# A change to a kernel

A Trainium2 kernel in raw Bass. Each change is traced through the code before it is run; then its result is given, and at the end why.

## The kernel

This version passes the check below. Parts that the changes do not touch are left out, as marked.

~~~python
from contextlib import ExitStack
import numpy as np
import concourse.bass as bass
from concourse import mybir
F32 = mybir.dt.float32
F32R = mybir.dt.float32r
BF16 = mybir.dt.bfloat16
ALU = mybir.AluOpType
ACT = mybir.ActivationFunctionType
AX = mybir.AxisListType
P = 128
BATCH, SEQ, EMB = 2, 2048, 256
TOK = BATCH * SEQ
TILES = TOK // P
SBLK = TOK // 512
KC = EMB // P
HEADS, DH = 16, 16
GRP = 4
# ... lines 19 to 21 left out
EXPERTS, INNER, TAPS, RH = 8, 512, 4, 128
CCH = INNER // P
EPS = 1e-5
SCORE_SCALE = float(DH) ** -0.5
NEG = -1e30
SPLIT_Q = (0, 0, 0, 1, 1, 2)
SPLIT_K = (0, 1, 2, 0, 1, 0)
QK_ROWS = DH * len(SPLIT_Q)
MAX_ROWS = 3 * GRP
S_ROWS = QK_ROWS + MAX_ROWS
# ... lines 32 to 37 left out
class Chain:
    def __init__(self, eng, sem, base=0):
        self.eng, self.sem, self.base, self.n = eng, sem, base, 0
    def __call__(self, ins):
        ins.then_inc(self.sem, 1)
        self.n += 1
        self.eng.wait_ge(self.sem, self.base + self.n)
# ... lines 45 to 50 left out
class Norm:
    def __init__(self, env, name, sb, ps, used=None, per=1, outputs=None):
        sem = env["sem"]
        self.used, self.per = used, per
        self.env, self.res, self.outputs = env, env["res"], outputs
# ... lines 56 to 58 left out
        self.eps, self.nhalf, self.threehalf, self.power = (sb("n_" + n, [P, 4]) for n in ("eps", "nhalf", "threehalf", "power"))
# ... lines 60 to 63 left out
        self.ps_t = ps("ps_t", [P, KC, 512])
# ... lines 65 to 67 left out
        self.high_done_s, self.low_done_s, self.set_s = sem(name + "_high"), sem(name + "_low"), sem(name + "_set")
# ... lines 69 to 73 left out
        for buf, value in ((self.eps, EPS), (self.nhalf, -0.5), (self.threehalf, 1.5), (self.power, -0.5)):
            pool.memset(buf[:], value).then_inc(self.set_s, 1)
        pool.wait_ge(self.set_s, 4)
    def root_of(self, pool, i, j):
        link = Chain(pool, self.root_chain_s, i * 6)
# ... lines 79 to 86 left out
        pool.tensor_tensor(self.rstd[:, j], y, sq, ALU.mult).then_inc(self.root_done_s, 1)
    def norm(self, dve, i, j):
        link = Chain(dve, self.var_chain_s, i * 6)
        st = self.stats[:, j]
        for t in range(4):
            ins = dve.bn_stats(st[:, t], self.res[:, i * 4 + t, :])
        link(ins)
        even, odd = st[:, :, 1], st[:, :, 4]
        mean, var, tmp = self.mean[:, j], self.var[:, j], self.tmp[:, j]
        link(dve.tensor_tensor(mean, even, odd, ALU.add))
        link(dve.tensor_scalar(mean, mean, 0.5, None, ALU.mult))
        link(dve.tensor_tensor(tmp, even, odd, ALU.subtract))
        link(dve.scalar_tensor_tensor(out=tmp, in0=tmp, scalar=0.25, in1=tmp, op0=ALU.mult, op1=ALU.mult))
        link(dve.tensor_tensor(var, st[:, :, 2], st[:, :, 5], ALU.add))
        dve.scalar_tensor_tensor(out=var, in0=var, scalar=1.0 / EMB, in1=tmp, op0=ALU.mult, op1=ALU.add)\
           .then_inc(self.var_ready_s, 1)
    def apply(self, dve, i, j):
        dve.wait_ge(self.root_done_s, i + 1)
        dve.wait_ge(self.transposed_s, i + 1)
        for t in range(4):
# ... lines 107 to 112 stand in the diff
        for c in range(KC):
            for t in range(4):
                ins = pe.transpose(self.ps_t[:, c, t * P:(t + 1) * P], self.xn[:, j, t, c * P:(c + 1) * P],
                                   self.env["ident"][:])
        ins.then_inc(self.transposed_s, 1)
    def high(self, act, i, j):
# ... lines 119 to 121 left out
        act.activation(self.hi(i, j), self.ps_t[:], ACT.Copy).then_inc(self.high_done_s, 1)
    def low(self, dve, i, j):
        dve.wait_ge(self.high_done_s, i + 1)
        dve.tensor_tensor(self.lo(i, j), self.ps_t[:], self.hi(i, j).bitcast(F32), ALU.subtract)\
# ... lines 126 to 132 stand in the diff
        def ps(name, shape):
            return ctx.enter_context(nc.psum_tensor("pj_" + name, shape, F32))
# ... lines 135 to 172 stand in the diff
                act.wait_ge(loaded_w, 48)
                act.activation(w_hi[:], w_raw[:], ACT.Copy).then_inc(w_hi_done, 1)
                norm.high(act, 0, 0)
                def step(i, p, left):
                    if left > 0:
                        norm.high(act, i + 1, 1 - p)
                    act.wait_ge(stored[p], (i - p) * 32 + 64)
                    for j in range(4):
                        act.wait_ge(projected, i * 6 + j + 1 + 12)
                        act.activation(part[:, p, j, 0], ps_p[:, j], ACT.Copy).then_inc(first_done, 1)
                    for j in range(2):
                        act.wait_ge(projected, i * 6 + j + 5 + 12)
                        act.activation(v_all[:, bass.ds(i * 4 + 2 * j, 2), :, :].rearrange("p a h d -> p (a h d)"),
                                       ps_p[:, 4 + j], ACT.Copy).then_inc(v_done, 1)
                    for j in range(4):
                        act.wait_ge(rest_done, i * 4 + j + 1 + 4)
                        act.activation(part[:, p, j, 1], rest[:, j], ACT.Copy).then_inc(mid_done, 1)
                pipeline(act, step)
            @block.gpsimd
            def _(pool):
                pool.sem_inc(low_done, 4)
                norm.constants(pool)
                for i in range(3):
                    norm.root_of(pool, i, i % 2)
                def step(i, p, left):
                    if left > 2:
                        norm.root_of(pool, i + 3, 1 - p)
                    for j in range(4):
                        pool.wait_ge(mid_done, i * 4 + j + 1)
                        pool.tensor_tensor(part[:, p, j, 2], rest[:, j], part[:, p, j, 1], ALU.subtract)\
                            .then_inc(low_done, 1)
                pipeline(pool, step)
# ... lines 205 to 219 stand in the diff
                    if left > 0:
                        norm.low(dve, i + 1, 1 - p)
                    for j in range(4):
                        dve.wait_ge(first_done, i * 4 + j + 1)
                        dve.wait_ge(low_done, i * 4 + j + 1)
                        dve.tensor_tensor(rest[:, j], ps_p[:, j], part[:, p, j, 0], ALU.subtract).then_inc(rest_done, 1)
# ... lines 226 to 231 stand in the diff
                pe.sem_inc(norm.low_done_s, 1)
                pe.sem_inc(projected, 12)
                pe.wait_ge(loaded_c, env["const_dmas"] * 16)
                norm.turn(pe, 0, 0)
                pe.wait_ge(w_lo_done, 1)
                def step(i, p, left):
# ... lines 238 to 251 left out
                    for j in range(2):
                        pe.wait_ge(v_done, i * 2 + j + 1)
                        for t in range(2):
                            n = 0
                            tok = slice((2 * j + t) * P, (2 * j + t + 1) * P)
                            for c in range(KC):
                                for a, b in ((hi, w_hi), (lo, w_hi), (hi, w_lo)):
                                    ins = pe.matmul(ps_p[:, 4 + j, t * EMB:(t + 1) * EMB], a[:, c, tok], b[:, 2, c],
                                                    start=(n == 0), stop=(n == 3 * KC - 1))
# ... lines 261 to 266 stand in the diff
def max_stream():
    out = []
    for b, q in attention_blocks():
        block = [("max", b, q, qt, pair, ch) for qt in range(4) for pair in range(GRP // 2) for ch in range(q + 1)]
# ... lines 271 to 273 left out
    out, wait = [], 0
    for step, last in steps_of_max:
# ... lines 276 to 297 left out
    order = []
    for x, (b, q, u) in enumerate(tiles):
        mine = ahead[x]
        cut = 1
# ... lines 302 to 312 left out
def phase_attention(nc, env, qk_parts, max_rows):
    with ExitStack() as ctx:
        def sb(name, shape, dt=F32):
            return ctx.enter_context(nc.sbuf_tensor("at_" + name, shape, dt))
# ... lines 317 to 324 stand in the diff
        mx = sb("mx", [P, 4, GRP, QBLK])
        nm = sb("nm", [P, 4, GRP])
        nm_r = sb("nm_r", [P, 4, GRP])
# ... lines 328 to 334 left out
        prologue, order = attention_prologue(), attention_order()
        kinds = [o[0] for o in order]
        n_score, n_value, n_block = kinds.count("score"), kinds.count("value"), BATCH * QBLK
        SLOT_KINDS = ("max", "lift", "turn")
        n_pro = sum(o[0] in SLOT_KINDS for o in prologue)
# ... lines 340 to 346 stand in the diff
        slot_made, slot_read = sem("at_slot_made"), sem("at_slot_read")
        nm_ready, lift_chain = sem("at_nm_ready"), sem("at_lift_chain")
# ... lines 349 to 354 left out
        def item_end(b, g):
            return g * n_value - (BATCH - 1 - b) * (n_value // BATCH)
        with nc.Block() as block:
            @block.sync
# ... lines 359 to 378 stand in the diff
                for b in range(BATCH):
                    pool.memset(vb[b][:, :, :, DH:], 1.0).then_inc(v_ones, 1)
                for g in steps(pool, NGRP):
                    for b in range(BATCH):
                        if not first(g):
                            pool.wait_ge(valued, item_end(b, g))
                        for t in range(KTILES):
                            ins = pool.tensor_copy(vb[b][:, t, :, 0:DH], v_all[:, b * KTILES + t, bass.ts(g, GRP), :])
                        ins.then_inc(v_copied[b], 1)
            @block.tensor
            def _(pe):
                pe.wait_ge(rows_set, BATCH * 16)
                def max_step(step, slot, g, ahead):
                    _, b, q, qt, pair, ch = step
                    if (qt, pair, ch) == (0, 0, 0) and q == 0:
                        pe.wait_ge(qk_loaded[b], (g + 1 + ahead) * QK_DMAS * 16)
                    diag = ch == q
# ... lines 396 to 413 left out
                for step in prologue:
# ... lines 415 to 417 left out
                        max_step(step, k % 2, 0, 0)
                    elif step[0] == "lift":
                        lift(k % 2, n_lift)
                        n_lift += 1
                    k += step[0] in SLOT_KINDS
                with pe.Fori(0, NGRP) as g:
                    s = k = v = n_lift = n_turn = 0
                    for step in order:
                        kind, b, q = step[:3]
                        if kind in SLOT_KINDS:
# ... lines 428 to 443 left out
                        elif kind == "value":
                            u = step[3]
                            if u == 0 and q == 0:
                                pe.wait_ge(v_copied[b], g + 1)
                                pe.wait_ge(v_ones, BATCH)
# ... lines 449 to 470 left out
            def _(act):
                with act.Fori(0, NGRP) as g:
                    s = n = k = 0
                    turn_slot = 0
                    for step in order:
                        kind, b, q = step[:3]
                        if kind == "score":
# ... lines 478 to 483 left out
                            act.activation(probs[:, unit % 2, h, 0:width], ps_s[:, s % S_BANKS, 0:width], ACT.Exp,
                                           scale=SCORE_SCALE).then_inc(exped, 1)
# ... lines 486 to 496 left out
            def _(dve):
                def max_step(step, slot, made):
                    _, b, q, qt, pair, ch = step
# ... lines 500 to 528 left out
                with dve.Fori(0, NGRP) as g:
                    k = n_lift = n_turn = 0
                    for step in order:
                        kind, b, q = step[:3]
                        made = g * n_slot + n_pro + k
# ... lines 534 to 540 left out
                        elif kind == "turn":
                            dve.wait_ge(slot_made, made + 1)
# ... lines 543 to 549 left out
                            dve.tensor_tensor(r, r, gain[:].rearrange("p t h d -> p t (h d)"), ALU.add)\
                                .then_inc(slot_read, 1)
                            n_turn += 1
# ... lines 553 to 559 stand in the diff
        def ps(n, shape):
# ... lines 561 to 583 stand in the diff
                        sp.wait_ge(added, s + 1 + 1)
                        sp.dma_start(ov[:, bass.ts(s, 4), :], res[:, bass.ts(s, 4), :]).then_inc(stored, 16)
                    sp.wait_ge(stored, SBLK * 16)
            @block.scalar
            def _(act):
# ... lines 589 to 595 stand in the diff
                        norm.high(act, i + 1, 1 - p)
                pipeline(act, step)
            @block.gpsimd
            def _(pool):
                norm.constants(pool)
                for i in range(3):
                    norm.root_of(pool, i, i % 2)
                def step(i, p, left):
                    if left > 2:
                        norm.root_of(pool, i + 3, 1 - p)
                pipeline(pool, step)
# ... lines 607 to 632 stand in the diff
                    if left > 1:
                        norm.apply(dve, i + 2, p)
# ... lines 635 to 638 left out
                    dve.wait_ge(made, i + 1 + 2)
                    r = res[:, bass.ds(i * 4, 4), :]
                    dve.scalar_tensor_tensor(out=r, in0=ps_f[:], scalar=scale[:, 0:1], in1=r,
                                             op0=ALU.mult, op1=ALU.add).then_inc(added, 1)
                pipeline(dve, step)
            @block.tensor
            def _(pe):
# ... lines 646 to 664 stand in the diff
                    norm.wait_parts(pe, i)
                    pe.wait_ge(added, i + 1)
                    for t in range(4):
                        n = 0
                        for c in range(KC):
                            for a in (norm.xt_hi, norm.xt_lo):
                                ins = pe.matmul(ps_f[:, t], a[:, p, c, t * P:(t + 1) * P], w_tern[:, c],
                                                start=(n == 0), stop=(n == 2 * KC - 1))
# ... lines 673 to 679 stand in the diff
        def ps(n, shape):
            return ctx.enter_context(nc.psum_tensor("rt_" + n, shape, F32))
        def sem(n):
            return env["sem"]("rt_" + n)
        ident, res, ht_hi, ht_lo = env["ident"], env["res"], env["ht_hi"], env["ht_lo"]
        norm = Norm(env, "rt_n", sb, ps, outputs=(ht_hi, ht_lo))
        w1_raw = sb("w1_raw", [P, KC, RH])
        w1_hi = sb("w1_hi", [P, KC, RH], F32R)
        w1_lo = sb("w1_lo", [P, KC, RH], F32R)
        w2 = sb("w2", [P, EXPERTS])
        res_cur = sb("res_cur", [P, 2, 4, EMB])
# ... lines 691 to 693 left out
        idx = sb("idx", [P, TILES, EXPERTS])
        cand = sb("cand", [P, TILES, EXPERTS])
# ... lines 696 to 702 stand in the diff
        ps_c = ps("ps_c", [P, 2, P])
        loaded, w1_hi_done, w1_lo_done = sem("loaded"), sem("w1_hi"), sem("w1_lo")
        hidden, silu_done, logit = sem("hidden"), sem("silu"), sem("logit")
# ... lines 706 to 767 stand in the diff
                    if left > 2:
# ... lines 769 to 772 left out
                dve.wait_ge(logit, SBLK + 2)
                dve.wait_ge(idx_done, 1)
# ... lines 775 to 785 left out
                dve.tensor_tensor(cand[:], lg[:], wide(m1), ALU.subtract).then_inc(shifted, 1)
# ... lines 787 to 800 left out
            def _(pe):
# ... lines 802 to 807 left out
                def step(i, p, left):
# ... lines 809 to 820 left out
                    pe.wait_ge(moved, i + 1)
# ... lines 822 to 825 left out
                    ins.then_inc(turned, 1)
# ... lines 827 to 837 left out
def phase_mixture(nc, env, win_t, conv_w, conv_b, wout_t, comb_t, keep_hist):
    with ExitStack() as ctx:
        def sb(n, shape, dt=F32):
            return ctx.enter_context(nc.sbuf_tensor("mx_" + n, shape, dt))
        def ps(n, shape):
            return ctx.enter_context(nc.psum_tensor("mx_" + n, shape, F32))
# ... lines 844 to 856 stand in the diff
        comb = sb("comb", [P, 2, 512])
# ... lines 858 to 863 left out
        part = sb("part", [P, KC, 512])
        ps_x, ps_z = ps("ps_x", [P, 2, 512]), ps("ps_z", [P, 2, 512])
        ps_o = ps("ps_o", [P, 2, KC, 512])
        def w_in(buf, par, c, col):
            at = c * 2 * INNER + col
            return buf[:, par, at:at + P]
# ... lines 870 to 877 stand in the diff
        hist_done, weighted, added = sem("hist"), sem("weighted"), sem("added")
        CH_E = SBLK * CCH
# ... lines 880 to 887 left out
        with nc.Block() as block:
            @block.sync
            def _(sp):
# ... lines 891 to 911 stand in the diff
            @block.tensor
            def _(pe):
                pe.sem_inc(o_made, ACT_BUFS)
                def gated_in(par, e, s, j, n, c):
                    k = n * CCH + c
                    if s is not None and c == 0:
                        pe.wait_ge(w_lo_done, (e + 1) * CCH)
                    tok = bass.ds(s * 512, 512)
                    for out, made, freed, col in ((ps_x, x_made, x_copied, INNER), (ps_z, z_made, gated, 0)):
# ... lines 921 to 927 left out
                        ins.then_inc(made, 1)
# ... lines 929 to 949 left out
            @block.scalar
            def _(act):
# ... lines 952 to 959 stand in the diff
                    act.wait_ge(lo_done, k + 1)
                    act.activation(act_x[:, c % 2], conv[:, c % 2], ACT.Silu).then_inc(silu_done, 1)
                def cut(n, c):
# ... lines 963 to 965 left out
                    act.activation(act_hi[:, c], act_x[:, c % 2], ACT.Copy).then_inc(hi_done, 1)
                with act.Fori(0, EXPERTS // 2) as pair:
                    for par, e, s, j, n, prev in walk(act, pair):
                        for c in range(CCH):
# ... lines 970 to 972 left out
                            act.activation(xin[:, c, HIST:], ps_x[:, c % 2], ACT.Copy).then_inc(x_copied, 1)
# ... lines 974 to 980 left out
                            if isinstance(s, int) and s == 1:
                                if c == 0:
                                    act.wait_ge(w_loaded, (e + 2) * 32)
# ... lines 984 to 990 left out
                    last = (pair + 1) * 2 * SBLK - 1
# ... lines 992 to 995 left out
            def _(dve):
# ... lines 997 to 1029 left out
                with dve.Fori(0, EXPERTS // 2) as pair:
                    for par, e, s, j, n, prev in walk(dve, pair):
                        for c in range(CCH):
# ... lines 1033 to 1037 left out
                            if c == CCH - 1 and prev is not None:
                                dve.wait_ge(comb_loaded[1 - j], (n + j) * 8)
                                weigh(1 - j, n - 1)
                    last = (pair + 1) * 2 * SBLK - 1
                    multiply(last, CCH - 1)
                    dve.wait_ge(comb_loaded[1], (last + 1) * 8)
                    weigh(1, last)
            @block.gpsimd
            def _(pool):
                pool.sem_inc(lo_done, 2)
                pool.sem_inc(added, 1)
                def cut_weights(e, par, piece):
                    at = slice(piece * PIECE, (piece + 1) * PIECE)
                    pool.wait_ge(w_hi_done, e * CCH + piece + 1)
                    pool.tensor_tensor(w_lo[:, par, at], w_raw[:, at], w_hi[:, par, at].bitcast(F32), ALU.subtract)\
                        .then_inc(w_lo_done, 1)
                def low(n, c):
                    k = n * CCH + c
                    pool.wait_ge(hi_done, k + 1)
                    pool.tensor_tensor(act_lo[:, c], act_x[:, c % 2], act_hi[:, c].bitcast(F32), ALU.subtract)\
                        .then_inc(lo_done, 1)
                def accumulate(s, n):
# ... lines 1060 to 1067 stand in the diff
                            if isinstance(s, int) and s == 1:
                                cut_weights(e + 1, 1 - par, c)
# ... lines 1070 to 1078 left out
                    last = (pair + 1) * 2 * SBLK - 1
# ... lines 1080 to 1082 left out
def transformer(nc, x, wq_t, wk_t, wv_t, win_t, conv_w, conv_b, wout_t, w1_t, w2_t, wf_t,
                identity, identity_b, mask_q, mask_k, max_rows, ones, keep_hist, out):
    qk_parts = nc.dram_tensor("qk_parts", [2, 3, EMB, TOK], BF16, kind="Internal").ap()
    comb_t = nc.dram_tensor("comb_t", [TILES, EXPERTS, P], F32, kind="Internal").ap()
    with ExitStack() as ctx:
        def keep(name, shape, dt=F32):
            return ctx.enter_context(nc.sbuf_tensor("sb_" + name, shape, dt))
        env = {"sem": lambda name: ctx.enter_context(nc.semaphore(name))}
        consts = {"ident": (identity, F32, P), "ones": (ones, F32, P), "identb": (identity_b, BF16, P),
                  "mask_q": (mask_q, BF16, P), "mask_k": (mask_k, BF16, P)}
        for name, (_, dt, n) in consts.items():
# ... lines 1094 to 1116 stand in the diff
    import concourse.bacc as bacc
    from concourse.bass_utils import run_bass_kernel_spmd
# ... lines 1119 to 1146 left out
~~~

## The check

Each version is built for the chip and then run in the instruction-level simulator with its race detector on. The run must end, and the outputs must be finite and agree with the reference within bounds. A version can fail by a data race, a semaphore race, a deadlock, NaN or inf, wrong values, a read of memory that it has not written, or a refusal by the build. The simulator fills memory that was never written with NaN and refuses most reads of bytes that still belong to an earlier tile. The race detector takes semaphore waits and drains, with what follows from them, as order. Queue order serves between TensorE's matmuls and transposes, except in the row-tile case below; on another engine it does not order a compute instruction's write after an earlier compute instruction's read, whatever the distance. It also counts as data races, when nothing orders them, two engines on one PSUM bank and 32-partition quadrant, reads included; two matmuls from different row tiles of one tiling mode into one bank and quadrant; and two Pool instructions in which different Q7 cores both read or both write the same 16 partitions, the cores being counted from each operand's start partition. A wait on an engine's compute instruction covers its earlier compute instructions. Most reads of SBUF or PSUM bytes last written under another tensor's name are refused, padding included.

## Change 1, to the kernel above

~~~diff
--- before.py
+++ after.py
@@ -107,6 +107,15 @@
             ins = dve.tensor_scalar(self.xn[:, j, t], self.res[:, i * 4 + t, :], self.mean[:, j, t:t + 1],
                                     self.rstd[:, j, t:t + 1], ALU.subtract, ALU.mult)
         ins.then_inc(self.normed_s, 1)
+    def begin(self, dve, ready):
+        for i in range(2):
+            ready(i)
+            self.norm(dve, i, i)
+        self.apply(dve, 0, 0)
+        ready(2)
+        self.norm(dve, 2, 0)
+        self.apply(dve, 1, 1)
+        self.low(dve, 0, 0)
     def turn(self, pe, i, j):
         pe.wait_ge(self.normed_s, i + 1)
         pe.wait_ge(self.low_done_s, i + 1)
@@ -126,7 +135,13 @@
            .then_inc(self.low_done_s, 1)
     def wait_parts(self, pe, i):
         pe.wait_ge(self.low_done_s, i + 1 + 1)
-def phase_project(nc, env, x, wq_t, wk_t, wv_t, qk_parts):
+def load_qk(sp, env, qk_parts, b, g):
+    for t, (buf, split) in enumerate(((env["q"][b], SPLIT_Q), (env["k"][b], SPLIT_K))):
+        for r, p in enumerate(split):
+            src = qk_parts[t, p, bass.ts(g, GRP * DH), b * SEQ:(b + 1) * SEQ]
+            sp.dma_start(buf[DH * r:DH * (r + 1)], src.rearrange("(j d) t -> d j t", d=DH))\
+              .then_inc(env["qk_loaded"][b], 16)
+def phase_project(nc, env, consts, x, wq_t, wk_t, wv_t, wf_t, qk_parts):
     with ExitStack() as ctx:
         def sb(name, shape, dt=F32):
             return ctx.enter_context(nc.sbuf_tensor("pj_" + name, shape, dt))
@@ -135,38 +150,50 @@
         def sem(name):
             return env["sem"]("pj_" + name)
         res, v_all = env["res"], env["v_all"]
+        part = sb("part", [P, 2, 4, 3, 512], BF16)
         w_raw = sb("w_raw", [P, 3, KC, EMB])
         w_hi = sb("w_hi", [P, 3, KC, EMB], F32R)
         w_lo = sb("w_lo", [P, 3, KC, EMB], F32R)
-        part = sb("part", [P, 2, 4, 3, 512], BF16)
         rest = sb("rest", [P, 4, 512])
         ps_p = ps("ps_p", [P, 6, 512])
+        f_raw, below = sb("f_raw", [P, KC, EMB]), sb("below", [P, KC, EMB])
+        absum, abcopy, half, nhalf = (sb(n, [P, 1]) for n in ("absum", "abcopy", "half", "neg_half"))
+        w_tern, scale = env["w_tern"], env["scale"]
         loaded_x = [sem("loaded_x0"), sem("loaded_x1"), sem("loaded_x_rest")]
         loaded_w, loaded_c = sem("loaded_w"), env["const_loaded"]
         w_hi_done, w_lo_done = sem("w_hi"), sem("w_lo")
         projected, first_done, rest_done, mid_done, low_done = (
             sem("projected"), sem("first"), sem("rest"), sem("mid"), sem("low"))
         norm = Norm(env, "pj_n", sb, ps, projected, 6)
-        v_done, stored = sem("v_done"), [sem("stored0"), sem("stored1")]
+        v_done, stored = sem("v_done"), env["stored"]
+        f_loaded, f_summed, f_total, f_chain = sem("f_loaded"), sem("f_summed"), sem("f_total"), sem("f_chain")
         with nc.Block() as block:
             @block.sync
             def _(sp):
                 for j in range(2):
                     sp.sem_inc(stored[j], 64)
                 xv = x.rearrange("b (n p) d -> p (b n) d", p=P)
-                for s in range(SBLK):
+                def load_x(s):
                     sp.dma_start(res[:, 4 * s:4 * s + 4, :], xv[:, 4 * s:4 * s + 4, :]).then_inc(loaded_x[min(s, 2)], 16)
-                    if s < 3:
-                        w = (wq_t, wk_t, wv_t)[s]
-                        sp.dma_start(w_raw[:, s], w.rearrange("(c p) n -> p c n", p=P)).then_inc(loaded_w, 16)
+                load_x(0)
+                for s, w in enumerate((wq_t, wk_t, wv_t)):
+                    sp.dma_start(w_raw[:, s], w.rearrange("(c p) n -> p c n", p=P)).then_inc(loaded_w, 16)
+                load_x(1)
+                for name, (src, _, _) in consts.items():
+                    sp.dma_start(env[name][:], src).then_inc(env["const_loaded"], 16)
+                for s in range(2, SBLK):
+                    load_x(s)
+                sp.dma_start(f_raw[:], wf_t.rearrange("(c p) n -> p c n", p=P)).then_inc(f_loaded, 16)
                 def step(i, p, left):
                     for j in range(4):
                         dst = qk_parts[j // 2, :, (j % 2) * P:(j % 2 + 1) * P, bass.ds(i * 512, 512)]
                         sp.wait_ge(low_done, i * 4 + j + 1 + 4)
                         sp.dma_start(dst.rearrange("a p t -> p a t"), part[:, p, j]).then_inc(stored[p], 16)
+                    if left == SBLK // 2 - 2:
+                        for j in range(2):
+                            sp.wait_ge(stored[j], (i + 1) * 32 + 64)
+                        load_qk(sp, env, qk_parts, 0, 0)
                 pipeline(sp, step)
-                for j in range(2):
-                    sp.wait_ge(stored[j], (SBLK // 2 + 1) * 64)
             @block.scalar
             def _(act):
                 act.sem_inc(v_done, 2)
@@ -205,15 +232,12 @@
             @block.vector
             def _(dve):
                 dve.sem_inc(rest_done, 4)
-                for i in range(2):
-                    dve.wait_ge(loaded_x[i], 16)
-                    norm.norm(dve, i, i)
-                    norm.apply(dve, i, i)
-                dve.wait_ge(loaded_x[2], 16 * (SBLK - 2))
-                norm.norm(dve, 2, 0)
-                dve.wait_ge(w_hi_done, 1)
-                dve.tensor_tensor(w_lo[:], w_raw[:], w_hi[:].bitcast(F32), ALU.subtract).then_inc(w_lo_done, 1)
-                norm.low(dve, 0, 0)
+                def ready(i):
+                    dve.wait_ge(loaded_x[i], 16 if i < 2 else 16 * (SBLK - 2))
+                    if i == 2:
+                        dve.wait_ge(w_hi_done, 1)
+                        dve.tensor_tensor(w_lo[:], w_raw[:], w_hi[:].bitcast(F32), ALU.subtract).then_inc(w_lo_done, 1)
+                norm.begin(dve, ready)
                 def step(i, p, left):
                     if left > 1:
                         norm.apply(dve, i + 2, p)
@@ -226,6 +250,17 @@
                         if j == 1 and left > 2:
                             norm.norm(dve, i + 3, 1 - p)
                 pipeline(dve, step)
+                link = Chain(dve, f_chain)
+                dve.wait_ge(f_loaded, 16)
+                link(dve.tensor_reduce(absum[:], f_raw[:], AX.XY, ALU.add, apply_absolute_value=True))
+                dve.tensor_copy(abcopy[:], absum[:]).then_inc(f_summed, 1)
+                dve.wait_ge(f_total, 1)
+                link(dve.tensor_scalar(scale[:], norm.ps_t[:, 0, 0:1], 1.0 / (EMB * EMB), EPS, ALU.mult, ALU.max))
+                link(dve.tensor_scalar(half[:], scale[:], 0.5, None, ALU.mult))
+                link(dve.tensor_scalar(nhalf[:], scale[:], -0.5, None, ALU.mult))
+                link(dve.tensor_scalar(below[:], f_raw[:], nhalf[:, 0:1], None, ALU.is_lt))
+                dve.scalar_tensor_tensor(out=w_tern[:], in0=f_raw[:], scalar=half[:, 0:1], in1=below[:],
+                                         op0=ALU.is_gt, op1=ALU.subtract)
             @block.tensor
             def _(pe):
                 pe.sem_inc(norm.transposed_s, 2)
@@ -261,6 +296,9 @@
                                     n += 1
                         ins.then_inc(projected, 1)
                 pipeline(pe, step)
+                pe.wait_ge(norm.low_done_s, SBLK + 1)
+                pe.wait_ge(f_summed, 1)
+                pe.matmul(norm.ps_t[:, 0, 0:1], env["ones"][:], abcopy[:], start=True, stop=True).then_inc(f_total, 1)
 LEAD = 18
 def attention_blocks():
     return [(b, q) for b in range(BATCH) for q in range(QBLK)]
@@ -317,8 +355,9 @@
         sem = env["sem"]
         ident, identb, mask_q, mask_k = env["ident"], env["identb"], env["mask_q"], env["mask_k"]
         res, v_all = env["res"], env["v_all"]
-        kb = [sb(f"k{b}", [S_ROWS, GRP, SEQ], BF16) for b in range(BATCH)]
-        qb = [sb(f"q{b}", [S_ROWS, GRP, SEQ], BF16) for b in range(BATCH)]
+        env["k"].append(sb("k1", [S_ROWS, GRP, SEQ], BF16))
+        env["q"].append(sb("q1", [S_ROWS, GRP, SEQ], BF16))
+        kb, qb = env["k"], env["q"]
         vb = [sb(f"v{b}", [P, KTILES, GRP, 32]) for b in range(BATCH)]
         probs = sb("probs", [P, 2, GRP, 512])
         o_t = sb("o_t", [P, 512])
@@ -340,7 +379,7 @@
         pro_lifts = sum(o[0] == "lift" for o in prologue)
         n_slot = sum(k in SLOT_KINDS for k in kinds)
         assert n_pro % 2 == 0 and n_slot % 2 == 0 and n_score % GRP == 0 and n_value % 2 == 0
-        qk_loaded = [sem(f"at_qk_loaded{b}") for b in range(BATCH)]
+        qk_loaded = env["qk_loaded"]
         v_copied = [sem(f"at_v_copied{b}") for b in range(BATCH)]
         rows_set, v_ones = sem("at_rows_set"), sem("at_v_ones")
         scored, exped, valued = sem("at_scored"), sem("at_exped"), sem("at_valued")
@@ -359,20 +398,15 @@
             def _(sp):
                 for b in range(BATCH):
                     sp.dma_start(kb[b][QK_ROWS:S_ROWS], max_rows).then_inc(rows_set, 16)
-                def load(b, g):
-                    for t, (buf, split) in enumerate(((qb[b], SPLIT_Q), (kb[b], SPLIT_K))):
-                        for r, p in enumerate(split):
-                            src = qk_parts[t, p, bass.ts(g, GRP * DH), b * SEQ:(b + 1) * SEQ]
-                            sp.dma_start(buf[DH * r:DH * (r + 1)], src.rearrange("(j d) t -> d j t", d=DH))\
-                              .then_inc(qk_loaded[b], 16)
-                load(0, 0)
-                load(1, 0)
+                for j in range(2):
+                    sp.wait_ge(env["stored"][j], (SBLK // 2 + 1) * 64)
+                load_qk(sp, env, qk_parts, 1, 0)
                 with sp.Fori(1, NGRP) as g:
                     for b in range(BATCH):
                         sp.wait_ge(valued, item_end(b, g))
-                        load(b, g)
+                        load_qk(sp, env, qk_parts, b, g)
                 sp.wait_ge(valued, item_end(0, NGRP))
-                load(0, 0)
+                load_qk(sp, env, qk_parts, 0, 0)
                 sp.wait_ge(qk_loaded[0], (NGRP + 1) * QK_DMAS * 16)
             @block.gpsimd
             def _(pool):
@@ -553,7 +587,7 @@
                         k += kind in SLOT_KINDS
 def transposed_block(res, s):
     return res[:, bass.ts(s, 4), :].rearrange("p t d -> p (t d)").rearrange("p (c q) -> p c q", c=KC)
-def phase_ffn(nc, env, name, w_t, untranspose, out=None):
+def phase_ffn(nc, env, name, untranspose, out=None):
     with ExitStack() as ctx:
         def sb(n, shape, dt=F32):
             return ctx.enter_context(nc.sbuf_tensor(f"{name}_{n}", shape, dt))
@@ -561,23 +595,15 @@
             return ctx.enter_context(nc.psum_tensor(f"{name}_{n}", shape, F32))
         def sem(n):
             return env["sem"](f"{name}_{n}")
-        ident, ones, res = env["ident"], env["ones"], env["res"]
-        w_raw = sb("w_raw", [P, KC, EMB])
-        w_tern = sb("w_tern", [P, KC, EMB], F32R)
-        below = sb("below", [P, KC, EMB])
-        absum = sb("absum", [P, 1])
-        scale, half, nhalf = sb("scale", [P, 1]), sb("half", [P, 1]), sb("nhalf", [P, 1])
+        ident, res, w_tern, scale = env["ident"], env["res"], env["w_tern"], env["scale"]
         ps_f = ps("ps_f", [P, 4, EMB])
-        ps_w = ps("ps_w", [P, 512])
-        ps_a = ps("ps_a", [P, 4, EMB])
-        loaded, summed, total, tern = sem("loaded"), sem("summed"), sem("total"), sem("tern")
-        made, added, chain = sem("made"), sem("added"), sem("chain")
+        ps_a = ps("ps_a", [P, 2, 4, EMB])
+        made, added = sem("made"), sem("added")
         turned, joined, stored = sem("turned"), sem("joined"), sem("stored")
         norm = Norm(env, name + "_n", sb, ps, made)
         with nc.Block() as block:
             @block.sync
             def _(sp):
-                sp.dma_start(w_raw[:], w_t.rearrange("(c p) n -> p c n", p=P)).then_inc(loaded, 16)
                 if out is not None:
                     ov = out.rearrange("b (n p) d -> p (b n) d", p=P)
                     with sp.Fori(0, SBLK) as s:
@@ -589,7 +615,7 @@
                 if untranspose:
                     for s in range(SBLK):
                         act.wait_ge(turned, s + 1)
-                        act.activation(res[:, 4 * s:4 * s + 4, :], ps_a[:], ACT.Copy).then_inc(joined, 1)
+                        act.activation(res[:, 4 * s:4 * s + 4, :], ps_a[:, s % 2], ACT.Copy).then_inc(joined, 1)
                 norm.high(act, 0, 0)
                 def step(i, p, left):
                     if left > 0:
@@ -607,26 +633,10 @@
             @block.vector
             def _(dve):
                 dve.sem_inc(added, 1)
-                link = Chain(dve, chain)
-                dve.wait_ge(loaded, 16)
-                link(dve.tensor_reduce(absum[:], w_raw[:], AX.XY, ALU.add, apply_absolute_value=True))
-                dve.tensor_copy(half[:], absum[:]).then_inc(summed, 1)
-                for i in range(2):
+                def ready(i):
                     if untranspose:
                         dve.wait_ge(joined, i + 1)
-                    norm.norm(dve, i, i)
-                    norm.apply(dve, i, i)
-                if untranspose:
-                    dve.wait_ge(joined, 3)
-                norm.norm(dve, 2, 0)
-                dve.wait_ge(total, 1)
-                link(dve.tensor_scalar(scale[:], ps_w[:, 0:1], 1.0 / (EMB * EMB), EPS, ALU.mult, ALU.max))
-                link(dve.tensor_scalar(half[:], scale[:], 0.5, None, ALU.mult))
-                link(dve.tensor_scalar(nhalf[:], scale[:], -0.5, None, ALU.mult))
-                link(dve.tensor_scalar(below[:], w_raw[:], nhalf[:, 0:1], None, ALU.is_lt))
-                dve.scalar_tensor_tensor(out=w_tern[:], in0=w_raw[:], scalar=half[:, 0:1], in1=below[:],
-                                         op0=ALU.is_gt, op1=ALU.subtract).then_inc(tern, 1)
-                norm.low(dve, 0, 0)
+                norm.begin(dve, ready)
                 if untranspose:
                     dve.wait_ge(joined, SBLK)
                 def step(i, p, left):
@@ -646,19 +656,16 @@
                 pe.sem_inc(norm.transposed_s, 2)
                 pe.sem_inc(norm.low_done_s, 1)
                 pe.sem_inc(made, 2)
-                pe.wait_ge(summed, 1)
-                pe.matmul(ps_w[:, 0:1], ones[:], half[:], start=True, stop=True).then_inc(total, 1)
                 if untranspose:
                     for s in range(SBLK):
-                        if s:
-                            pe.wait_ge(joined, s)
+                        if s > 1:
+                            pe.wait_ge(joined, s - 1)
                         for t in range(4):
                             for c in range(KC):
-                                ins = pe.transpose(ps_a[:, t, c * P:(c + 1) * P],
+                                ins = pe.transpose(ps_a[:, s % 2, t, c * P:(c + 1) * P],
                                                    transposed_block(res, s)[:, c, t * P:(t + 1) * P], ident[:])
                         ins.then_inc(turned, 1)
                 norm.turn(pe, 0, 0)
-                pe.wait_ge(tern, 1)
                 def step(i, p, left):
                     if left > 0:
                         norm.turn(pe, i + 1, 1 - p)
@@ -673,7 +680,14 @@
                                 n += 1
                     ins.then_inc(made, 1)
                 pipeline(pe, step)
-def phase_router(nc, env, w1_t, w2_t, comb_t):
+WIN, WOUT = KC * 2 * INNER, CCH * EMB
+def load_weights(sp, env, win_t, wout_t, e):
+    w_raw = env["w_raw"]
+    sp.dma_start(w_raw[:, 0:WIN].rearrange("p (c n) -> p c n", c=KC),
+                 win_t[bass.ds(e, 1)].rearrange("a (c p) n -> p (a c) n", p=P)).then_inc(env["w_loaded"], 16)
+    sp.dma_start(w_raw[:, WIN:].rearrange("p (c n) -> p c n", c=CCH),
+                 wout_t[bass.ds(e, 1)].rearrange("a (c p) n -> p (a c) n", p=P)).then_inc(env["w_loaded"], 16)
+def phase_router(nc, env, w1_t, w2_t, win_t, wout_t):
     with ExitStack() as ctx:
         def sb(n, shape, dt=F32):
             return ctx.enter_context(nc.sbuf_tensor("rt_" + n, shape, dt))
@@ -696,7 +710,7 @@
         pick1 = sb("pick1", [P, TILES, EXPERTS])
         pick2 = sb("pick2", [P, TILES, EXPERTS])
         m1, m2 = sb("m1", [P, TILES]), sb("m2", [P, TILES])
-        comb_tt = sb("comb_tt", [P, 2, P])
+        comb_tt = env["comb_tt"]
         ps_r = ps("ps_r", [P, 512])
         ps_l = ps("ps_l", [P, TILES, EXPERTS])
         ps_b = ps("ps_b", [P, KC, 512])
@@ -706,62 +720,64 @@
         shifted, exp_done, comb_done, comb_turned, comb_copied = (
             sem("shifted"), sem("exp"), sem("comb"), sem("comb_turned"), sem("comb_copied"))
         moved, turned, kept = sem("moved"), sem("turned"), sem("kept")
-        chain, stored, idx_done = sem("chain"), sem("stored"), sem("idx")
+        chain, idx_done = sem("chain"), sem("idx")
         with nc.Block() as block:
             @block.sync
             def _(sp):
                 sp.dma_start(w1_raw[:], w1_t.rearrange("(c p) n -> p c n", p=P)).then_inc(loaded, 16)
                 sp.dma_start(w2[:], w2_t).then_inc(loaded, 16)
-                sp.wait_ge(comb_copied, 1)
-                for half in range(2):
-                    dst = comb_t[half * 16:(half + 1) * 16].rearrange("a e t -> (a e) t")
-                    sp.dma_start(dst, comb_tt[:, half]).then_inc(stored, 16)
-                sp.wait_ge(stored, 32)
+                load_weights(sp, env, win_t, wout_t, 0)
             @block.gpsimd
             def _(pool):
                 pool.iota(idx[:], pattern=[[0, TILES], [1, EXPERTS]], base=0, channel_multiplier=0,
                           allow_small_or_imprecise_dtypes=True).then_inc(idx_done, 1)
                 norm.constants(pool)
-                def move(i, p):
-                    pool.wait_ge(turned, i + 1)
-                    pool.tensor_copy(res_cur[:, p], res[:, bass.ds(i * 4, 4), :]).then_inc(moved, 1)
-                move(0, 0)
                 for i in range(3):
                     norm.root_of(pool, i, i % 2)
                 def step(i, p, left):
                     if left > 2:
                         norm.root_of(pool, i + 3, 1 - p)
-                    if left > 0:
-                        move(i + 1, 1 - p)
                 pipeline(pool, step)
+                pool.wait_ge(env["w_hi_done"], CCH)
+                pool.tensor_tensor(env["w_lo"][:, 0], env["w_raw"][:], env["w_hi"][:, 0].bitcast(F32), ALU.subtract)\
+                    .then_inc(env["w_lo_done"], CCH)
             @block.scalar
             def _(act):
                 act.sem_inc(silu_done, 1)
                 act.sem_inc(kept, 1)
                 act.wait_ge(loaded, 32)
                 act.activation(w1_hi[:], w1_raw[:], ACT.Copy).then_inc(w1_hi_done, 1)
+                def move(i, p):
+                    src = res[:].rearrange("p t d -> p (t d)")[:, bass.ds(i * (4 * EMB), 4 * EMB)]
+                    act.activation(res_cur[:, p].rearrange("p t d -> p (t d)"), src, ACT.Copy).then_inc(moved, 1)
+                act.wait_ge(turned, 2)
+                move(0, 0)
                 norm.high(act, 0, 0)
                 def step(i, p, left):
                     if left > 0:
                         norm.high(act, i + 1, 1 - p)
                     act.wait_ge(hidden, i + 1)
                     act.wait_ge(logit, i + 1)
+                    act.wait_ge(turned, i + 2)
                     act.activation(rh[:, p], ps_r[:], ACT.Silu).then_inc(silu_done, 1)
+                    if left > 0:
+                        move(i + 1, 1 - p)
                     act.wait_ge(turned, i + 1 + 2)
                     act.activation(transposed_block(res, i), ps_b[:], ACT.Copy).then_inc(kept, 1)
                 pipeline(act, step)
+                act.wait_ge(env["w_loaded"], 32)
+                act.activation(env["w_hi"][:, 0], env["w_raw"][:], ACT.Copy).then_inc(env["w_hi_done"], CCH)
                 act.wait_ge(shifted, 1)
                 act.activation(ex[:], cand[:], ACT.Exp).then_inc(exp_done, 1)
             @block.vector
             def _(dve):
                 link = Chain(dve, chain)
-                for i in range(2):
-                    norm.norm(dve, i, i)
-                    norm.apply(dve, i, i)
-                norm.norm(dve, 2, 0)
-                dve.wait_ge(w1_hi_done, 1)
-                dve.tensor_tensor(w1_lo[:], w1_raw[:], w1_hi[:].bitcast(F32), ALU.subtract).then_inc(w1_lo_done, 1)
-                norm.low(dve, 0, 0)
+                def ready(i):
+                    if i == 2:
+                        dve.wait_ge(w1_hi_done, 1)
+                        dve.tensor_tensor(w1_lo[:], w1_raw[:], w1_hi[:].bitcast(F32), ALU.subtract)\
+                            .then_inc(w1_lo_done, 1)
+                norm.begin(dve, ready)
                 def step(i, p, left):
                     if left > 1:
                         norm.apply(dve, i + 2, p)
@@ -844,13 +860,10 @@
         def sem(n):
             return env["sem"]("mx_" + n)
         res, ht_hi, ht_lo = env["res"], env["ht_hi"], env["ht_lo"]
-        WIN, WOUT = KC * 2 * INNER, CCH * EMB
         PIECE = (WIN + WOUT) // CCH
         HIST = TAPS - 1
         ACT_BUFS = 4
-        w_raw = sb("w_raw", [P, WIN + WOUT])
-        w_hi = sb("w_hi", [P, 2, WIN + WOUT], F32R)
-        w_lo = sb("w_lo", [P, 2, WIN + WOUT], F32R)
+        w_raw, w_hi, w_lo = env["w_raw"], env["w_hi"], env["w_lo"]
         cw = sb("cw", [P, EXPERTS, CCH, TAPS])
         cb = sb("cb", [P, EXPERTS, CCH])
         keep = sb("keep", [P, SBLK])
@@ -870,8 +883,9 @@
         def w_out(buf, par, ch, half):
             at = WIN + ch * EMB + half * P
             return buf[:, par, at:at + P]
-        w_loaded, c_loaded, comb_loaded = sem("w_loaded"), sem("c_loaded"), [sem("comb_loaded0"), sem("comb_loaded1")]
-        w_hi_done, w_lo_done, hist_zero = sem("w_hi"), sem("w_lo"), sem("hist_zero")
+        w_loaded, w_hi_done, w_lo_done = env["w_loaded"], env["w_hi_done"], env["w_lo_done"]
+        c_loaded, comb_stored, comb_loaded = sem("c_loaded"), sem("comb_stored"), [sem("comb_loaded0"), sem("comb_loaded1")]
+        hist_zero = sem("hist_zero")
         x_made, z_made, o_made = sem("x_made"), sem("z_made"), sem("o_made")
         x_copied, gated, silu_done, hi_done = sem("x_copied"), sem("gated"), sem("silu"), sem("hi")
         tap, mul_done, lo_done = sem("tap"), sem("mul"), sem("lo")
@@ -891,21 +905,19 @@
                 sp.dma_start(cw[:], conv_w).then_inc(c_loaded, 16)
                 sp.dma_start(cb[:], conv_b).then_inc(c_loaded, 16)
                 sp.dma_start(keep[:], keep_hist).then_inc(c_loaded, 16)
-                def load_weights(e):
-                    sp.dma_start(w_raw[:, 0:WIN].rearrange("p (c n) -> p c n", c=KC),
-                                 win_t[bass.ds(e, 1)].rearrange("a (c p) n -> p (a c) n", p=P)).then_inc(w_loaded, 16)
-                    sp.dma_start(w_raw[:, WIN:].rearrange("p (c n) -> p c n", c=CCH),
-                                 wout_t[bass.ds(e, 1)].rearrange("a (c p) n -> p (a c) n", p=P)).then_inc(w_loaded, 16)
+                for half in range(2):
+                    dst = comb_t[half * 16:(half + 1) * 16].rearrange("a e t -> (a e) t")
+                    sp.dma_start(dst, env["comb_tt"][:, half]).then_inc(comb_stored, 16)
+                sp.wait_ge(comb_stored, 32)
                 def turn(pair, last):
                     for par, e, s, j, n, prev in walk(sp, pair):
                         if isinstance(s, int) and s == 0:
                             sp.wait_ge(w_lo_done, (e + 1) * CCH)
-                            load_weights(EXPERTS - 1 if last and par else e + 1)
+                            load_weights(sp, env, win_t, wout_t, EXPERTS - 1 if last and par else e + 1)
                         sp.wait_ge(weighted, n + 1)
                         src = comb_t[bass.ds(s * 4, 4), bass.ds(e, 1), :].rearrange("a e t -> e a t")
                         sp.dma_start(comb[:, j].rearrange("p (a t) -> p a t", a=4), src.to_broadcast([P, 4, P]))\
                           .then_inc(comb_loaded[j], 16)
-                load_weights(0)
                 with sp.Fori(0, EXPERTS // 2 - 1) as pair:
                     turn(pair, False)
                 turn(EXPERTS // 2 - 1, True)
@@ -952,8 +964,6 @@
                 act.sem_inc(x_copied, 2)
                 act.sem_inc(gated, 2)
                 act.sem_inc(silu_done, 2)
-                act.wait_ge(w_loaded, 32)
-                act.activation(w_hi[:, 0], w_raw[:], ACT.Copy).then_inc(w_hi_done, CCH)
                 def silu(n, c):
                     k = n * CCH + c
                     act.wait_ge(tap, (k + 1) * TAPS)
@@ -1060,8 +1070,6 @@
                     pool.wait_ge(weighted, n + 1 + 2)
                     r = res[:, bass.ds(s * 4, 4), :].rearrange("p t d -> p (t d)")
                     pool.tensor_tensor(r, r, part[:].rearrange("p c q -> p (c q)"), ALU.add).then_inc(added, 1)
-                for piece in range(CCH):
-                    cut_weights(0, 0, piece)
                 with pool.Fori(0, EXPERTS // 2) as pair:
                     for par, e, s, j, n, prev in walk(pool, pair):
                         for c in range(CCH):
@@ -1094,23 +1102,28 @@
             env[name] = keep(name, [P, n], dt)
         env["res"] = keep("res", [P, TILES, EMB])
         env["const_loaded"], env["const_dmas"] = env["sem"]("const_loaded"), len(consts)
-        with nc.Block() as block:
-            @block.sync
-            def _(sp):
-                for name, (src, _, _) in consts.items():
-                    sp.dma_start(env[name][:], src).then_inc(env["const_loaded"], 16)
-                sp.wait_ge(env["const_loaded"], len(consts) * 16)
+        env["w_tern"], env["scale"] = keep("w_tern", [P, KC, EMB], F32R), keep("scale", [P, 1])
         with ExitStack() as attention:
             env["v_all"] = attention.enter_context(nc.sbuf_tensor("v_all", [P, TILES, HEADS, DH], F32))
-            phase_project(nc, env, x, wq_t, wk_t, wv_t, qk_parts)
+            for name in ("k", "q"):
+                env[name] = [attention.enter_context(nc.sbuf_tensor(f"at_{name}0", [S_ROWS, GRP, SEQ], BF16))]
+            env["qk_loaded"] = [env["sem"](f"qk_loaded{b}") for b in range(BATCH)]
+            env["stored"] = [env["sem"](f"qk_stored{j}") for j in range(2)]
+            phase_project(nc, env, consts, x, wq_t, wk_t, wv_t, wf_t, qk_parts)
             phase_attention(nc, env, qk_parts, max_rows)
-        phase_ffn(nc, env, "f1", wf_t, False)
+        phase_ffn(nc, env, "f1", False)
         with ExitStack() as mixture:
-            env["ht_hi"] = mixture.enter_context(nc.sbuf_tensor("ht_hi", [P, KC, TOK], F32R))
-            env["ht_lo"] = mixture.enter_context(nc.sbuf_tensor("ht_lo", [P, KC, TOK], F32R))
-            phase_router(nc, env, w1_t, w2_t, comb_t)
+            def for_mixture(name, shape, dt=F32):
+                return mixture.enter_context(nc.sbuf_tensor(name, shape, dt))
+            env["ht_hi"], env["ht_lo"] = (for_mixture(n, [P, KC, TOK], F32R) for n in ("ht_hi", "ht_lo"))
+            env["w_raw"] = for_mixture("w_raw", [P, WIN + WOUT])
+            env["w_hi"], env["w_lo"] = (for_mixture(n, [P, 2, WIN + WOUT], F32R) for n in ("w_hi", "w_lo"))
+            env["comb_tt"] = for_mixture("comb_tt", [P, 2, P])
+            for name in ("w_loaded", "w_hi_done", "w_lo_done"):
+                env[name] = env["sem"](name)
+            phase_router(nc, env, w1_t, w2_t, win_t, wout_t)
             phase_mixture(nc, env, win_t, conv_w, conv_b, wout_t, comb_t, keep_hist)
-        phase_ffn(nc, env, "f2", wf_t, True, out)
+        phase_ffn(nc, env, "f2", True, out)
 def kernel(L0_attn_a_x, L0_attn_a_Wq, L0_attn_a_Wk, L0_attn_a_Wv, L0_attn_b_in_proj_w, L0_attn_b_conv_w,
            L0_attn_b_conv_b, L0_attn_b_out_proj_w, L0_attn_b_router_w1, L0_attn_b_router_w2, L0_ffn_weight):
     import ml_dtypes
~~~

### Trace

1. Hunks in order.
- `Norm.begin`: DVE order becomes norm0, norm1, apply0, norm2, apply1, low0.
- `load_qk`: shared loader into `env["q"]`, `env["k"]`, incrementing `qk_loaded[b]`.
- Project buffers: `part` is allocated first; `f_raw`, `below`, `absum`, `abcopy`, `half`, `neg_half` are new; `stored` comes from env.
- Project SP: constants and `f_raw` load here; `load_qk(0, 0)` is issued mid-pipeline; the final `stored` waits leave.
- Project DVE and PE tails: ternary weights, summed through `norm.ps_t[:, 0, 0:1]`.
- Attention: `k0`, `q0` come from the outer scope, `k1`, `q1` are local; SP waits `stored` before `load_qk(1, 0)`.
- FFN: weight preparation, `ps_w` and `tern` go; `ps_a` becomes two slots, with wait `joined >= s - 1`.
- Router: `move` goes from Pool to ACT; expert 0 load, hi and lo are done here; the `comb_t` store leaves.
- Mixture: the `comb_t` store arrives; weights and their semaphores come from env.
- Top level: the constants block goes; new long-lived tensors.

2. `begin`: does norm(2, 0) overwrite `mean[:, 0]` while apply(0, 0) still reads it? apply0 waits `root_done_s >= 1`, so root0 has consumed `var[:, 0]`. norm2 starts with `bn_stats` and `link(ins)`, a DVE wait on an instruction later than apply0, which covers apply0 before the `mean` write. The `stats[:, 0]` overwrite follows norm1's links. The Chain bases 0, 6, 12 keep their order. apply1 needs root1 only, and `low(0)` needs turn0, which needs apply0, so no cycle forms.

3. Early `load_qk`. SBLK = 8, `left == 2`. `pipeline` is left out. With `left > 0` guarding i+1, `left == 2` would mean i = 5 if left counts all remaining steps. Semaphore values: `stored[p]` starts at 64 and gains 64 per step of its parity. After i = 5, each holds 64 + 3·64 = 256, and the wait is (5+1)·32 + 64 = 256, an exact match. For i = 3 the formula gives 192, also exact. Batch 0 needs tokens 0 to 2047, steps 0 to 3, covered in either case. An even i would give a value of 32 mod 64, a partial count, but the formula fits the odd case. Later stores write batch 1 columns, disjoint from the batch 0 reads. SP issues no further store before passing the wait, so the count is unambiguous. How `left` behaves inside a dynamic loop is in the left-out lines.

4. ACT's wait `stored[p] >= (i - p) * 32 + 64` is unchanged: i = 2 waits 128, i = 7 waits 256. The final count (4+1)·64 = 320 is now awaited in attention before `load_qk(1, 0)`. The last stores may still read `part` after the project block ends, and attention reuses those bytes. `part` is the first project tensor, and `k1`, `q1` are the first local ones shown. `part` takes 2·4·3·512·2 = 24576 bytes per partition; `k1` plus `q1` take 2·4·2048·2 = 32768. So `part` lies under `k1` (0 to 16383) and half of `q1`, if lines 313 to 319 allocate nothing earlier, and none is printed.

5. Who writes `k1` first? The attention SP code begins:
`for b in range(BATCH): sp.dma_start(kb[b][QK_ROWS:S_ROWS], max_rows).then_inc(rows_set, 16)`
and only afterwards waits `env["stored"][j]`. For b = 1 this DMA writes partitions 96 to 107 of `k1`, all 16384 bytes. In `part`, slot p = 0 spans bytes 0 to 12287 and p = 1 spans 12288 to 24575, so bytes 12288 to 16383 hold `part[:, 1, 0]` and part of `part[:, 1, 1]`. The stores of step 7 (p = 1) read exactly these on all 128 partitions. SP last waited `stored` at step 3's point (i at most 5), and ACT's last waits are 256 for both parities, covering steps up to 4 and 5. The stores of steps 6 and 7 are covered by no printed wait before the `max_rows` write. The Trainium skill, "DMA: Bandwidth & Descriptors", states that DMAs on one queue are not ordered and that only the completion semaphore gives order. The passing code closed this with the removed `sp.wait_ge(stored[j], (SBLK // 2 + 1) * 64)`. Whether a block end drains DMA queues is not printed; every phase of the passing code waits its DMAs by hand. Finding: an unordered DMA write over bytes that a store still reads.

6. PE tail in project. The matmul into `ps_t[:, 0, 0:1]` waits `low_done_s >= 9`: 1 preset plus 8 lows, and each low waits its high. Both readers are finished. `ones` is covered by PE's `loaded_c` wait. DVE reads after `f_total`. fp32 by fp32 with one column matches the removed FFN matmul, one bank, `start=True`. The other tail ops are linked; `abcopy` removes the old reuse of `half`. The final `w_tern` write has no increment and relies on the block end for an engine instruction, two phases before its use.

7. FFN PSUM: `ps_f` 2 banks, `ps_a` 2·4·256·4 = 8192 bytes = 4 banks, `ps_t` 2 banks, total 8, which fits. Slot s % 2: s = 2 waits `joined >= 1`, s = 7 waits `joined >= 6`, so the copy of s − 2 is complete. ACT writes `res` block s after `turned >= s + 1`. The slots are in separate banks.

8. Router `move` on ACT. `turned` has preset 2, judging by `i + 1 + 2`. `move(i + 1, 1 - p)` writes the slot that PE read in step i − 1, whose increment makes `turned` = i + 2; the new wait is that value. PE's turn of step i needs `moved >= i + 1`, produced in ACT step i − 1, so there is no cycle. Copy back into `res` block i follows `turned >= i + 3`, which follows `moved`. This place closes.

9. Expert 0 weights. ACT waits `w_loaded >= 32`, adds 4 to `w_hi_done`; Pool waits 4 and adds 4 to `w_lo_done`, the same totals as four pieces. Mixture SP waits `w_lo_done >= 4` before reloading `w_raw`. `comb_tt` is written in the router and read by DMA after the block end; `comb_stored >= 32` precedes the broadcast loads. Space in the router: `res` 32, `ht` 64, weights 16 + 32 + 32, sum 176 KiB, plus `res_cur` 8, `xn` 8 and about 13 smaller, near 205 to 208 KiB. The left-out shapes stop a byte total. Project: 32 + 32 + 32 + 24 + 18 + 8 + 4 plus Norm, about 180 KiB.

10. Weighing. A space refusal in the router is possible but cannot be shown. The fault of step 5 follows from printed lines and allocation order: the `max_rows` write into `k1` overlaps `part` and precedes the `stored` waits. It is met at the start of attention. It could also be missed if the block end orders DMAs or the layout differs. The forecast is a data race.

Verdict before the run: it fails with a data race (chance of passing: 35 in 100).

### Result

The version failed with a data race.

~~~text
RaceCondition: Single-core race (core 0)
WRITE(at_k1) without proper synchronization with prior op READ(pj_part) that updates qk_stored0 to 272, but this WRITE only waited on qk_stored0 >= 256. Both are SDMA packets (numbered per (queue, engine) ring, over the whole run, in the order their producers registered them): prior is packets on HWDGE queue of SP (qSPDynamicHW) engines 0,1,2,3,4,5,6,7,8,9,10,11,12,13,14,15 (#53 on engine 0); current is packets on HWDGE queue of SP (qSPDynamicHW) engines 0,1,2,3,4,5,6,7,8,9,10,11 (#62 on engine 0): the two DMAs spray these bytes over their engines differently (or the simulator does not know wh [cut]
Prior Instruction I-181 :  SP DMACopy wait:S[pj_low]>=29 out=[dt.bfloat16@qk_parts_set+3072:[[4096, 128], [1048576, 3], [1, 512]]] in=[dt.bfloat16@pj_part_set:[[12288, 128], [512, 3], [1, 512]]] queue=qSPDynamicHW mode=Copy oob_is_err=True cce_op=AluOpType.bypass single_packet=False ant_dge_precooked=True  update:S[qk_stored0]+=16
Current Instruction I-1519 :  SP DMACopy out=[dt.bfloat16@at_k1_set+786432:[[8192, 12], [1, 8192]]] in=[dt.bfloat16@max_rows_set:[[8192, 12], [1, 8192]]] queue=qSPDynamicHW mode=Copy oob_is_err=True cce_op=AluOpType.bypass single_packet=False ant_dge_precooked=True  update:S[at_rows_set]+=16
~~~

## Trying a fix

Step 5 found this fault: the `max_rows` write (I-1519) into `at_k1` lies over `pj_part`. The run adds an earlier victim, the first store of step 6 (I-181), which takes `qk_stored0` to 272 while only 256 was awaited. The attention waits must precede that write.

~~~diff
--- before.py
+++ after.py
@@ -397,8 +397,8 @@
             @block.sync
             def _(sp):
+                for j in range(2):
+                    sp.wait_ge(env["stored"][j], (SBLK // 2 + 1) * 64)
                 for b in range(BATCH):
                     sp.dma_start(kb[b][QK_ROWS:S_ROWS], max_rows).then_inc(rows_set, 16)
-                for j in range(2):
-                    sp.wait_ge(env["stored"][j], (SBLK // 2 + 1) * 64)
                 load_qk(sp, env, qk_parts, 1, 0)
                 with sp.Fori(1, NGRP) as g:
~~~

Each `stored` semaphore ends at 64 + 4·64 = 320, the awaited value, so all reads of `part` are complete before SP writes `k1`. `load_qk(1, 0)` stays behind the same waits. No count or space total changes, and nothing the stores need comes later, so no deadlock arises. `vb` likely starts at byte 32768, past the 24576 bytes of `part`. The remaining risk is a second fault in the FFN, router or mixture changes, which this early stop hid. Chance of passing: 82 in 100.

The patched version passed the check.

The pass confirms that the two waits for 320 order SP's write into `k1` after the stores; the patched version was not run on a chip. It cures the fault. The `b = 0` load goes into `k0`, which does not reuse `part`, so it gives up its overlap with the last stores. Holding back only `b = 1` would spare it, but PE's first wait, `pe.wait_ge(rows_set, BATCH * 16)`, needs both loads.

## Why change 1 failed

Within one ring, that is one queue of one DMA engine, a later packet's write comes after an earlier packet's read. The message puts the store on engines 0 to 15 and the `max_rows` write on engines 0 to 11, and says that the two spray these bytes over their engines differently. The read and the write of one byte can therefore lie on different engines. The Trainium skill, "DMA: Bandwidth & Descriptors", states that nothing orders DMAs across the engines; a wait on the store's full completion count does order the write after the read. In the passing kernel SP's closing waits for 320 in the project block protected these bytes. On a chip the write could land before the store reads, putting `max_rows` data into `qk_parts`; how often is not known.

The trace in hindsight. Step 5 decided it, using step 4's overlap. It singled out step 7's stores of slot 1; the message names step 6's store of slot 0, which step 5 also listed as uncovered. Its statement that DMAs on one queue are not ordered at all is too strong: a write after an earlier read is ordered within one ring, and the race rests on the different spread over the engines, which step 5 did not trace.

Step 9 gives wrong sizes: `WIN + WOUT` is 2048 + 1024 = 3072 elements, so the weights take 12 + 24 + 24 KiB, not 16 + 32 + 32, and the sum is 156 KiB, not 176. The router's total and step 10's doubt about space were overstated; the build accepted the kernel.

Step 3 rested on the left-out `pipeline`; the awaited 256 fits i = 5 but does not prove it, since ACT's wait on `stored[0]` at step 6 is also 256. Step 4 assumed the allocation order; the message confirms that `at_k1` overlaps `part[:, 0, 0]`. Step 5's doubt is settled: the block end did not order these DMAs for the checker. Steps 6 and 8 relied on a block end and an inferred preset; the patched version leaves both as they were and passes.

To carry over. When a phase's closing wait on its store DMAs moves into the next phase, check that the first write to every newly allocated tensor that can reuse the stores' source bytes is ordered after it, small constant loads included. Issue order on the same queue protects a byte from a later DMA's write only where the read and the write run on the same DMA engine, which two DMAs of different shapes need not do.
